# A change to a kernel

A Trainium2 kernel in raw Bass. Each change is traced through the code before it is run; then its result is given, and at the end why.

## The inputs

From the reference program:

~~~python
kernel_name = 'mk_vit_tower_d2_tok_img1024_r4_a0db8c'
~~~

The reference program's inputs, by name, type and shape:

~~~text
x: float32 [16, 3, 96, 96]
L0_tok_W_lin: float32 [256, 768]
L0_tok_b_lin: float32 [256]
L0_tok_class_token: float32 [1, 1, 256]
L0_tok_position_embeddings: float32 [1, 37, 256]
L0_attn_norm1_w: float32 [256]
L0_attn_norm2_w: float32 [256]
L0_attn_g_wq: float32 [256, 256]
L0_attn_g_kv_down: float32 [256, 64]
L0_attn_g_k_up: float32 [64, 64]
L0_attn_g_v_up: float32 [64, 64]
L0_attn_g_wo: float32 [256, 256]
L0_attn_l_wq: float32 [256, 256]
L0_attn_l_wk: float32 [256, 64]
L0_attn_l_wv: float32 [256, 64]
L0_attn_l_wo: float32 [256, 256]
L0_ffn_gate_w: float32 [32, 256]
L0_ffn_gate_bias: float32 [32]
L0_ffn_expert_gate: float32 [32, 128, 256]
L0_ffn_expert_up: float32 [32, 128, 256]
L0_ffn_expert_down: float32 [32, 256, 128]
L0_ffn_shared_gate: float32 [256, 256]
L0_ffn_shared_up: float32 [256, 256]
L0_ffn_shared_down: float32 [256, 256]
L1_attn_qkv_w: float32 [768, 256]
L1_attn_qkv_b: float32 [768]
L1_attn_out_w: float32 [256, 256]
L1_attn_out_b: float32 [256]
L1_ffn_w1: float32 [1024, 256]
L1_ffn_b1: float32 [1024]
L1_ffn_w2: float32 [256, 1024]
L1_ffn_b2: float32 [256]
~~~

## The kernel

This version passes the check below. Parts that the changes do not touch are left out, as marked.

~~~python
from contextlib import ExitStack
import concourse.bass as bass
from concourse import mybir
B = 16
PATCH, GRID = 16, 6
S = GRID * GRID + 1
T = B * S
D = 256
P = 128
C = D // P
KT = 3 * PATCH * PATCH // P
HEADS, KVH, HD = 16, 4, 16
# ... lines 13 to 16 left out
PAIRS = B // 2
# ... lines 18 to 21 left out
G4 = HEADS // KVH
# ... lines 23 to 70 left out
def program(nc, x, w_lin, consts, consts_bf, vecs, g_wq, g_down, g_k, g_v, g_wo, l_wq, l_wk, l_wv, l_wo,
# ... lines 72 to 74 left out
    with ExitStack() as ctx:
        def sb(name, shape, dt=f32):
            return ctx.enter_context(nc.sbuf_tensor(name, shape, dt))
        def sem(name):
            return ctx.enter_context(nc.semaphore(name))
# ... lines 80 to 93 left out
        OT = C * T
# ... lines 95 to 109 left out
        ars0 = sb("ars0", [P, T])
        var = sb("var", [P, T])
        nt = sb("nt", [P, T])
# ... lines 113 to 117 left out
        ot4 = region[:, 0:OT].rearrange("p (c t) -> p c t", c=C)
# ... lines 119 to 129 left out
        mx = sb("mx", [P, 2, HEADS])
        ot = sb("ot", [P, C, T])
        sig = sb("sig", [P, TT, EXPERTS])
        choice = sb("choice", [P, TT, EXPERTS])
        masked = sb("masked", [P, TT, EXPERTS])
        repl = sb("repl", [P, TT, EXPERTS])
        wts = sb("wts", [P, TT, EXPERTS])
        top = sb("top", [P, TT, GROUPS, 8])
        gsum = sb("gsum", [P, TT, GROUPS])
        grank = sb("grank", [P, TT, GROUPS])
        ahead = sb("ahead", [P, TT, GROUPS, 2 * GROUPS])
        wsum = sb("wsum", [P, TT])
        zeros = sb("zeros", [P, HALF], bf16)
        wtr = sb("wtr", [P, TT, EXPERTS])
        xh = sb("xh", [P, C, T], f32r)
        xl = sb("xl", [P, C, T], f32r)
        kt = [z[:] for z in (ars0, var)]
        dg = xl[:].rearrange("p c t -> p (c t)").rearrange("p (k h s) -> p k h s", k=2, h=HEADS)
        NRING = 4
        ring_all = km[:].rearrange("p c i t -> p (c i t)")
        ring = [ring_all[:, i * EW:(i + 1) * EW] for i in range(NRING)]
        split_all = sb("split_all", [P, 2 * NRING * EW], f32r)
        wh = [split_all[:, i * EW:(i + 1) * EW] for i in range(NRING)]
        wl = [split_all[:, (NRING + i) * EW:(NRING + i + 1) * EW] for i in range(NRING)]
        wb = sb("wb", [P, NRING, T])
        pairs_r = split_all[:, 0:P]
        PW = 2 * (T + D)
# ... lines 157 to 162 stand in the diff
                 [z[:].rearrange("p c t -> p (c t)") for z in (x0, sq)])]
        sg, gu, act = ra, rb, rt
        ah = sb("ah", [P, 2, HALF], f32r)
        al = sb("al", [P, 2, HALF], f32r)
        hidq = km[:].rearrange("p c i t -> p (c i t)").bitcast(bf16)[:, 0:FC * T].rearrange("p (c t) -> p c t", c=FC)
        xq = sq[:].rearrange("p c t -> p (c t)").bitcast(bf16)[:, 0:C * T].rearrange("p (c t) -> p c t", c=C)
        peak = sb("peak", [P, FC])
        pk = sb("pk", [P, 6])
        pk1 = sb("pk1", [P, 4])
        pkp = sb("pkp", [P, 2, PEAK_PARTS])
        scale = sb("scale", [P, 4])
        inv = sb("inv", [P, 4])
        sxw = sb("sxw", [P, 2])
        b1s = sb("b1s", [P, FC])
        eps = sb("eps", [P, 4])
        spare = sb("spare", [P, 16])
        rc = sb("rc", [P, G4 * S])
        omean = sb("omean", [P, C])
        outbc = sb("outbc", [P, C])
        outc_sb = w2_sb[:, 0:C * D].rearrange("p (c d) -> p c d", c=C)
        psum = ctx.enter_context(nc.psum_tensor("psum", [P, 8, 512], f32))
        ps = [psum[:, i, :] for i in range(8)]
        def const(name, rows=P):
            a, b = CONST_COLS[name]
            return cst[0:rows, a:b]
        def vector(name):
            a, b = VEC_COLS[name]
# ... lines 190 to 192 left out
        def half(hf):
            return slice(hf * HALF, (hf + 1) * HALF)
# ... lines 195 to 203 left out
        s_hx = sem("residuals_added")
# ... lines 205 to 220 left out
        s_var = sem("variance_summed")
        s_ars = sem("table_rsqrt_ready")
        s_xw = sem("tokens_weighted")
        s_xn = sem("normalised_ready")
        s_vread = sem("variance_ahead_of_the_experts_read")
        s_x0s = sem("attention_stream_normalised")
        s_x0 = sem("attention_stream_ready")
        s_lat = sem("latent_summed")
        s_latv = sem("latent_copied")
        s_proj = sem("qk_projected")
        s_qcp = sem("qk_copied")
        s_swap = sem("qk_rows_exchanged")
        s_rope = sem("rope_products_ready")
        s_rsum = sem("rope_summed")
        s_rscaled = sem("rope_scaled")
        s_qsq = sem("qk_squares_ready")
        s_qms = sem("qk_mean_square_summed")
        s_qars = sem("qk_table_rsqrt_ready")
        s_qars2 = sem("qk_table_rsqrt_squared")
        s_qk = sem("qk_ready")
        s_km = sem("key_variants_ready")
        s_kmv = sem("vector_key_variants_ready")
        s_vps = sem("values_projected")
        s_v = sem("values_copied")
        s_v0 = sem("first_values_of_an_attention_copied")
        s_s = sem("scores_summed")
# ... lines 247 to 252 stand in the diff
        s_wts = sem("weights_ready")
        s_wtr = sem("weights_transposed")
        s_wout = sem("weight_rows_stored")
        s_wb = [sem(f"weights_on_all_partitions{i}") for i in range(NRING)]
        s_xh = sem("token_high_parts_ready")
        s_xs = sem("tokens_split")
        s_wsh = sem("expert_high_parts_ready")
        s_wsl = sem("expert_low_parts_ready")
        s_g = sem("gate_summed")
        s_u = sem("up_summed")
        s_sg = sem("silu_ready")
        s_act = sem("weighted_activation_ready")
        s_ah = sem("activation_high_part_ready")
        s_alp = sem("shared_activation_low_part_ready")
        s_al = sem("activation_low_part_ready")
        s_down = sem("down_summed")
        s_outb = sem("output_bias_ready")
        s_wcen = sem("output_weights_centred")
        s_cb = sem("output_bias_in_the_centred_stream")
        s_wc = sem("centred_attention_projected")
        s_cp = sem("first_half_of_the_projection_copied")
        s_c0 = sem("first_half_of_the_centred_stream_ready")
        s_wu = sem("last_attention_projected")
        s_hn = sem("last_projection_copied")
        s_qkps = sem("last_qk_projected")
        s_qkev = sem("last_q_copied")
# ... lines 279 to 320 left out
        def _(sp):
# ... lines 322 to 325 left out
            sp.dma_start(nt[:, 0:NBF], consts_bf).then_inc(s_cst, 16)
# ... lines 327 to 342 left out
            sp.wait_ge(s_s, 2 * PAIRS)
# ... lines 344 to 350 left out
            def spread_weights(i, row):
                sp.dma_start(wb[:, i, :], row.broadcast_to([P, T])).then_inc(s_wb[i], 16)
# ... lines 353 to 380 left out
        def _(pool):
# ... lines 382 to 386 left out
            nc.gpsimd.memset(qt[:, :, T:TP], 0.0).then_inc(s_init, 1)
            nc.gpsimd.memset(e[:, :, EC:], 1.0).then_inc(s_init, 1)
            def norm_weighted(n, weight, factor):
                src = x0 if n == 1 else xc
                for hf in range(2):
                    if n == 1:
                        pool.wait_ge(s_x0, C * (hf + 1))
                    else:
                        pool.wait_ge(s_cent, chunk_count(n, hf, C - 1))
                    for c in range(C):
                        ins = nc.gpsimd.tensor_scalar(xn[:, c, half(hf)], src[:, c, half(hf)],
                                                      weight[:, c:c + 1], -0.5 * factor, ALU.mult, ALU.mult)
                    ins.then_inc(s_xw, 1)
            def rope_sums(a):
                for u in range(NPROJ):
                    n = a * NPROJ + u
                    pool.wait_ge(s_rope, n + 1)
                    if n >= 2:
                        pool.wait_ge(s_qk, n - 1)
                    nc.gpsimd.tensor_tensor(rt[:, u % 2, :], ra[:, u % 2, :], rb[:, u % 2, :], ALU.add)\
                        .then_inc(s_rsum, 1)
                    pool.wait_ge(s_rsum, n + 1)
                    pool.wait_ge(s_qars, n + 1)
                    nc.gpsimd.tensor_tensor(rt[:, u % 2, :], rt[:, u % 2, :], rs[:, u % 2, :], ALU.mult)\
                        .then_inc(s_rscaled, 1)
            own = [0]
            def link(ins):
# ... lines 414 to 440 stand in the diff
                    .then_inc(s_wsl, 1)
            def activation_low_part(n, j):
                pool.wait_ge(s_ah, n + 1)
                nc.gpsimd.tensor_tensor(al[:, j, :], act[:, j, :], ah[:, j, :].bitcast(f32), ALU.subtract)\
                    .then_inc(s_alp, 1)
            for i in range(3):
                low_part(i, i)
            activation_low_part(0, 0)
            low_part(3, 3)
            for n in range(1, 2 * SHARED):
                activation_low_part(n, n % 2)
            def quantise_piece(k):
                w, wq_ = ((w1_sb, w1q), (w2_sb, w2q))[k // WPIECES]
                cols = slice(k % WPIECES * WPIECE, (k % WPIECES + 1) * WPIECE)
                nc.gpsimd.tensor_scalar(w[:, cols], w[:, cols], inv[:, k // WPIECES:k // WPIECES + 1], ROUND,
                                        ALU.mult, ALU.add).then_inc(s_wqt, 1)
                pool.wait_ge(s_wqt, k + 1)
                nc.gpsimd.tensor_scalar(wq_[:].rearrange("p c n -> p (c n)")[:, cols], w[:, cols], 1.0, -ROUND,
                                        ALU.mult, ALU.add).then_inc(s_wq, 1)
            def clear_piece(k):
                cols = slice(k * VPIECE, (k + 1) * VPIECE)
                nc.gpsimd.memset(region[:, cols], 0.0).then_inc(s_vz, 1)
            for u in range(NRING, UNITS):
                low_part(u, u % NRING)
                k = u - NRING
                if k == 0:
                    pool.wait_ge(s_sc, 1)
# ... lines 468 to 470 left out
                elif k < 2 * WPIECES + VPIECES:
                    clear_piece(k - 2 * WPIECES)
            for p in range(PAIRS):
                pool.wait_ge(s_mx, p + 1)
                if p >= 2:
                    pool.wait_ge(s_s, 2 * PAIRS + p - 1)
# ... lines 477 to 486 left out
        def _(act_e):
# ... lines 488 to 496 left out
            for k in range(KT):
# ... lines 498 to 501 left out
                if k:
                    nc.scalar.activation(pw_hi[i], w_lin_sb[:, k, :], ACT.Copy).then_inc(s_pwh, 1)
                for hf in range(2) if k else (1,):
                    nc.scalar.activation(px_hi[i][:, half(hf)], patches[:, k, half(hf)], ACT.Copy).then_inc(s_pxh, 1)
# ... lines 506 to 512 left out
            def norm(n, eps_at=0):
# ... lines 514 to 519 left out
                for hf in range(2):
# ... lines 521 to 523 left out
                    nc.scalar.activation(nt[:, half(hf)], ars[:, half(hf)], ACT.Square).then_inc(s_ars, 1)
# ... lines 525 to 528 left out
            def stream_rsqrt(hf):
# ... lines 530 to 532 left out
                nc.scalar.activation(nt[:, half(hf)], ars[:, half(hf)], ACT.Square).then_inc(s_ars, 1)
            def layer_norm_scale(hf):
                act_e.wait_ge(s_xn, hf + 1)
                nc.scalar.activation(var[:, half(hf)], ps[2 + hf][:, 0:HALF], ACT.Identity, bias=eps[:, 0:1])
                nc.scalar.activation(ars0[:, half(hf)], ps[2 + hf][:, 0:HALF], ACT.Abs_reciprocal_sqrt,
                                     bias=eps[:, 0:1]).then_inc(s_ars, 1)
            def latent_copied(hf):
                act_e.wait_ge(s_lat, hf + 1)
                nc.scalar.activation(latent[:, half(hf)], ps[2 + hf][0:LAT, 0:HALF], ACT.Copy).then_inc(s_latv, 1)
            def key_variants(a, hf):
                act_e.wait_ge(s_qk, a * NPROJ + QK_UNITS.index((2, hf)) + 1)
                if a == 1:
                    act_e.wait_ge(s_s, PAIRS)
                for g in range(ACT_VARIANTS):
                    ins = nc.scalar.activation(km[:, 0, g, half(hf)], sq[:, 0, half(hf)], ACT.Copy,
                                               scale=const("onehot4")[:, g:g + 1])
                ins.then_inc(s_km, 1)
            def qk_units(a):
                for u in range(NPROJ + 1):
# ... lines 552 to 558 left out
                    if u < NPROJ:
# ... lines 560 to 562 left out
                        nc.scalar.activation(qcopy[:, u % 2, :], ps[PROJ_BANKS[u % 3]][:, 0:HALF], ACT.Copy)\
# ... lines 564 to 573 left out
                        act_e.wait_ge(s_qars, m + 1)
                        nc.scalar.activation(rs2[:, (u - 1) % 2, :], rs[:, (u - 1) % 2, :], ACT.Square)\
                            .then_inc(s_qars2, 1)
                    if u >= 2 and QK_UNITS[u - 2][0] == 2:
                        key_variants(a, QK_UNITS[u - 2][1])
            def last_query_variants(hf):
                for c in range(C):
                    for g in range(4):
                        ins = nc.scalar.activation(qvar[hf][c][:, g, :], qt[:, c, half(hf)], ACT.Copy,
                                                   scale=const("onehot4")[:, g:g + 1])
                ins.then_inc(s_qvar, 1)
            def second_values_copied(a):
                if a == 0:
                    act_e.wait_ge(s_vz, 1)
                act_e.wait_ge(s_vps, 2 * a + 2)
                for g in range(2):
                    rows = slice(64 * g, 64 * g + S)
                    ins = nc.scalar.activation(v4[rows, HB:B, :, g, :],
                                               ps[2][rows, :].rearrange("p (i h d) -> p i h d", i=HB, h=KVH),
                                               ACT.Copy)
                ins.then_inc(s_v, 1)
            def exponentials(a, p):
                n = a * PAIRS + p
                act_e.wait_ge(s_s, n + 1)
                if n >= 2:
                    act_e.wait_ge(s_o, n - 1)
                sb0 = score_bank(a, p)
# ... lines 601 to 611 stand in the diff
                    load_table(ACT.Abs_reciprocal_sqrt)
                    stream_squares(0)
                    stream_rsqrt(0)
                    stream_squares(1)
                qk_units(a)
                load_table(ACT.Exp)
                attention(a)
            def high_part(u, i, r, reused=True):
                act_e.wait_ge(s_ring[i], r * 16 + 16)
                if reused:
                    act_e.wait_ge(s_down, 2 * (u - NRING + 1))
                    act_e.wait_ge(s_wsl, u - NRING + 1)
                nc.scalar.activation(wh[i], ring[i], ACT.Copy).then_inc(s_wsh, 1)
            AHEAD = 2
            load_table(ACT.Abs_reciprocal_sqrt)
            for i in range(2):
                high_part(i, i, 0, False)
            norm(2)
            load_table(ACT.Sigmoid)
            for hf in range(2):
                act_e.wait_ge(s_xn, 4 + hf + 1)
                nc.scalar.activation(xh[:, :, half(hf)], xn[:, :, half(hf)], ACT.Copy, scale=-0.5).then_inc(s_xh, 1)
                if hf == 0:
                    high_part(2, 2, 0, False)
            act_e.wait_ge(s_log, 1)
            nc.scalar.activation(sig[:].rearrange("p t n -> p (t n)"), ps[6][:, 0:TT * EXPERTS], ACT.Sigmoid, scale=-0.5)\
                .then_inc(s_sig, 1)
            load_table(ACT.Silu)
            def expert_unit(n, j, gate, bank=4):
# ... lines 641 to 643 left out
                nc.scalar.activation(ah[:, j, :], act[:, j, :], ACT.Copy).then_inc(s_ah, 1)
# ... lines 645 to 647 left out
            def rounded(n):
                act_e.wait_ge(s_act, n + 1)
                nc.scalar.activation(ah[:, n % 2, :], act[:, n % 2, :], ACT.Copy).then_inc(s_ah, 1)
# ... lines 651 to 681 left out
            def experts_copied(hf):
                act_e.wait_ge(s_down, 2 * UNITS - 2 + 2 * hf)
                nc.scalar.activation(h[:, 0, half(hf)], ps[hf][:, 0:HALF], ACT.Copy).then_inc(s_h, 1)
# ... lines 685 to 688 left out
            def rsqrt_of_half(hf):
# ... lines 690 to 692 left out
                nc.scalar.activation(nt[:, half(hf)], ars[:, half(hf)], ACT.Square).then_inc(s_ars, 1)
# ... lines 694 to 711 left out
            def last_values_copied(b):
                act_e.wait_ge(s_vps, 4 + b + 1)
                for j in range(2):
                    rows = slice(64 * j, 64 * j + S)
                    ins = nc.scalar.activation(v16[rows, 4 * b:4 * b + 4, :, j, :],
                                               ps[VALUE_BANKS[b]][rows, :].rearrange("p (i h d) -> p i h d", i=4, h=HEADS // 2),
                                               ACT.Copy, scale=-0.5)
# ... lines 719 to 722 left out
            def last_rsqrt(hf):
# ... lines 724 to 726 left out
                nc.scalar.activation(nt[:, half(hf)], ars[:, half(hf)], ACT.Square).then_inc(s_ars, 1)
# ... lines 728 to 735 left out
            for p in range(PAIRS - 1):
# ... lines 737 to 742 left out
            nc.scalar.activation(rt[:], psum[:, 2:4, 0:HALF], ACT.Copy).then_inc(s_cp, 1)
            exponentials(2, PAIRS - 1)
# ... lines 745 to 755 left out
            nc.scalar.activation(xn[:, :, half(1)], xn[:, :, half(1)], ACT.Copy, bias=ROUND, scale=inv[:, 2:3])\
# ... lines 757 to 769 left out
            for ch in range(ACT_CHUNKS):
                nc.scalar.activation(hid[:, ch, :], hid[:, ch, :], ACT.Copy, bias=ROUND, scale=inv[:, 3:4])\
# ... lines 772 to 776 left out
        def _(dve):
# ... lines 778 to 790 left out
            def norm_apply(n, count, eps_at=0, halves=range(2)):
                for hf in halves:
                    dve.wait_ge(s_ars, count + hf + 1)
                    t, y = nt[:, half(hf)], ars[:, half(hf)]
# ... lines 795 to 813 left out
            def scales_of(k, n, bank, count, factor=1.0, parts=1):
# ... lines 815 to 820 left out
                return nc.vector.reciprocal(inv[:, k:k + n], scale[:, k:k + n])
# ... lines 822 to 837 left out
                        nc.vector.tensor_tensor(images(ra[:, u % 2, :]), images(ps[PROJ_BANKS[u % 3]][:, 0:HALF]), cos,
                                                ALU.mult).then_inc(s_rope, 1)
                    if u == NPROJ:
                        first_values_copied(a)
                    if u >= 1:
                        w, k = u - 1, (u - 1) % 2
                        dve.wait_ge(s_qars2, n)
                        t = ps[MEAN_BANKS[w]][:, 0:HALF]
                        link(nc.vector.scalar_tensor_tensor(t, t, eps[:, 2:3], rs2[:, k, :], ALU.add, ALU.mult))
                        dve.wait_ge(s_rscaled, n)
                        j, hf = QK_UNITS[w]
                        dst = qt[:, j, half(hf)] if j < 2 else sq[:, 0, half(hf)]
                        ins = nc.vector.scalar_tensor_tensor(dst, t, -3.0, rt[:, k, :], ALU.add, ALU.mult)
                        ins.then_inc(s_qk, 1)
                    if u in (QK_UNITS.index((2, 0)) + 2, NPROJ):
                        hf = u // NPROJ
                        for g in range(ACT_VARIANTS, 4):
                            ins = nc.vector.tensor_scalar(km[:, 0, g, half(hf)], sq[:, 0, half(hf)],
                                                          const("onehot4")[:, g:g + 1], None, ALU.mult)
                        ins.then_inc(s_kmv, 1)
            def first_values_copied(a):
                if a == 0:
                    dve.wait_ge(s_vz, 1)
                dve.wait_ge(s_vps, 2 * a + 1)
                for g in range(2):
                    rows = slice(64 * g, 64 * g + S)
# ... lines 864 to 875 stand in the diff
                                        rc[:].rearrange("p (b c s) -> p b c s", b=2, c=C), ALU.mult).then_inc(s_on, 1)
            def normalise_outputs(p):
                n = 2 * PAIRS + p
                dve.wait_ge(s_o, n + 1)
                bank = ps[p % 2]
                dve.wait_ge(s_on, n)
                link(nc.vector.reciprocal(rc[:], bank[:, G4 * S:2 * G4 * S]))
                nc.vector.tensor_tensor(ot[:, :, 2 * p * S:2 * (p + 1) * S].rearrange("p c (b s) -> p b c s", b=2),
                                        bank[:, 0:G4 * S].rearrange("p (b c s) -> p b c s", b=2, c=C),
                                        rc[:].rearrange("p (b c s) -> p b c s", b=2, c=C), ALU.mult).then_inc(s_on, 1)
            def stream_added(hf):
                dve.wait_ge(s_wo, hf + 1)
                dve.wait_ge(s_x0s, hf + 1)
                for c in range(C):
                    nc.vector.tensor_tensor(x0[:, c, half(hf)], x0[:, c, half(hf)], ps[2 - 2 * hf + c][:, 0:HALF], ALU.add)\
                        .then_inc(s_x0, 1)
            nc.vector.memset(zeros[:], 0.0).then_inc(s_zero, 1)
            for k in range(KT):
                i = k % PATCH_SLOTS
                if k == 0:
                    dve.wait_ge(s_x[0], 32)
                    nc.vector.tensor_copy(pw_hi[0], w_lin_sb[:, 0, :]).then_inc(s_pfirst, 1)
                    nc.vector.tensor_copy(px_hi[0][:, half(0)], patches[:, 0, half(0)]).then_inc(s_pfirst, 1)
                    dve.wait_ge(s_pfirst, 1)
                else:
                    dve.wait_ge(s_pwh, k)
                nc.vector.tensor_tensor(pw_lo[i], w_lin_sb[:, k, :], pw_hi[i].bitcast(f32), ALU.subtract).then_inc(s_pwl, 1)
                for hf in range(2):
                    if k == 0 and hf == 0:
                        dve.wait_ge(s_pfirst, 2)
                    else:
                        dve.wait_ge(s_pxh, 2 * k + hf)
                    nc.vector.tensor_tensor(px_lo[i][:, half(hf)], patches[:, k, half(hf)],
                                            px_hi[i][:, half(hf)].bitcast(f32), ALU.subtract).then_inc(s_pxl, 1)
            dve.wait_ge(s_cst, 48)
            nc.vector.tensor_copy(cstb[:], nt[:, 0:NBF]).then_inc(s_init, 1)
            link(nc.vector.tensor_tensor(posb[:].rearrange("p c s -> p (c s)"), vector("pos"), vector("base"),
                                         ALU.add))
            for hf in range(2):
                dve.wait_ge(s_tok, hf + 1)
                for c in range(C):
                    ins = nc.vector.tensor_tensor(
                        h[:, c, half(hf)].rearrange("p (b s) -> p b s", s=S),
                        ps[2 * c + hf][:, 0:HALF].rearrange("p (b s) -> p b s", s=S),
                        bc(posb[:, c, :].unsqueeze(1), [P, HB, S]), ALU.add)
                ins.then_inc(s_h, 1)
            centre(0)
            norm_apply(0, 0, 1)
            for a in range(2):
# ... lines 925 to 933 stand in the diff
                    weight_peak(0, 0)
                    weight_peak(0, 1)
                    norm_apply(1, 4, 2, (0,))
                    dve.wait_ge(s_obias, 2)
                    nc.vector.tensor_tensor(outbc[:], outb[:], bc(ps[7][:, 4:5], [P, C]), ALU.subtract).then_inc(s_outb, 1)
                    stream_added(1)
                    weight_peak(0, 2)
# ... lines 941 to 948 stand in the diff
                    for m in range(C):
                        y = h[:, m, half(hf)]
                        ins = nc.vector.tensor_tensor(y, y, ps[4 + 2 * m + hf][:, 0:HALF], ALU.add)
                    ins.then_inc(s_h, 1)
                    if hf == 0:
                        weight_peak(1, 1)
                        weight_peak(1, 2)
            centre(2)
            weight_peak(1, 3)
            weight_peaks()
            norm_apply(2, 6)
            for hf in range(2):
                dve.wait_ge(s_xh, hf + 1)
                nc.vector.scalar_tensor_tensor(xl[:, :, half(hf)], xn[:, :, half(hf)], -0.5,
                                               xh[:, :, half(hf)].bitcast(f32), ALU.mult, ALU.subtract).then_inc(s_xs, 1)
            dve.wait_ge(s_pkb, 1)
            nc.vector.tensor_reduce(pk1[:, 0:2], ps[7][:, 0:2 * P].rearrange("p (n c) -> p n c", n=2), AX.X, ALU.max)\
                .then_inc(s_pkr, 1)
            def shared_product(n, j):
                dve.wait_ge(s_sg, n + 1)
                dve.wait_ge(s_u, n + 1)
                nc.vector.tensor_tensor(act[:, j, :], sg[:, j, :], ps[5 + 2 * j][:, 0:HALF], ALU.mult).then_inc(s_act, 1)
            dve.wait_ge(s_sig, 1)
            bias = bc(vector("gate_bias").unsqueeze(1), [P, TT, EXPERTS])
            link(nc.vector.tensor_tensor(choice[:], sig[:], bias, ALU.add))
            for t in range(TT):
                for g in range(GROUPS):
# ... lines 976 to 1010 left out
            link(nc.vector.reciprocal(wsum[:], wsum[:]))
# ... lines 1012 to 1018 left out
            nc.vector.reciprocal(inv[:, 0:2], scale[:, 0:2]).then_inc(s_sc, 1)
# ... lines 1020 to 1047 left out
            for j in range(2):
                nc.vector.tensor_tensor(act[:, j, :], ps[4 + 2 * j][:, 0:HALF], wb[:, 2, half(j)], ALU.mult).then_inc(s_act, 1)
# ... lines 1050 to 1055 left out
            nc.vector.tensor_tensor(act[:, 0, :], ps[5][:, 0:HALF], wb[:, 3, half(0)], ALU.mult).then_inc(s_act, 1)
            dve.wait_ge(s_sg, 8)
            nc.vector.tensor_tensor(gu[:, 1, :], ps[7][:, 0:HALF], wb[:, 3, half(1)], ALU.mult).then_inc(s_mulc, 1)
# ... lines 1059 to 1065 left out
            with dve.Fori(1, UNITS // NRING) as r:
                for i in range(NRING):
                    dve.wait_ge(s_wb[i], r * 16 + (16 if i >= SHARED else 0))
                    for j in range(2):
                        expert_unit(r * (2 * NRING) + (2 * i + j), j, ps[6 + j][:, 0:HALF], wb[:, i, half(j)])
            for u in range(UNITS - 2, UNITS):
                dve.wait_ge(s_wb[u % NRING], u // NRING * 16)
            def row_of(n):
                u, hf = LAST_UNITS[n]
                return wb[:, u % NRING, half(hf)]
# ... lines 1076 to 1120 left out
            for p in range(PAIRS + 2):
                if p < PAIRS:
# ... lines 1123 to 1133 left out
            for hf in range(2):
                dve.wait_ge(s_ars, 10 + hf + 1)
                t, y = nt[:, half(hf)], ars[:, half(hf)]
# ... lines 1137 to 1182 left out
        def _(pe):
# ... lines 1184 to 1256 left out
            def row_scores(p):
                pe.wait_ge(s_kvar, p // (PAIRS // 2) + 1)
# ... lines 1259 to 1270 left out
            def scores(a, p):
                n = a * PAIRS + p
# ... lines 1273 to 1282 left out
                else:
                    pe.wait_ge(s_dg, p + 1)
                    pe.wait_ge(s_qvar, p // (PAIRS // 2) + 1)
                    if p >= 1:
                        pe.wait_ge(s_e, n)
                    for gp in range(2):
                        mm(ps[b0 + gp][0:ROWS, 0:HALFPOS * S], pairs_r[:, 0:ROWS],
                           dg[:, p % 2, gp * HALFPOS:(gp + 1) * HALFPOS, :].rearrange("p h s -> p (h s)"),
                           True, False)
                if a == 2:
                    hf = p // (PAIRS // 2)
                    for b in range(2):
                        for c in range(C):
                            cols = slice((2 * b + c) * 2 * S, (2 * b + c + 1) * 2 * S)
                            for r in range(2):
                                rows = slice(64 * r, 64 * r + 64)
                                for g in range(2):
                                    ins = mm(ps[b0 + r][64 * g:64 * g + S, cols].rearrange("p (v s) -> p v s", v=2),
                                             kt[c][rows, image(2 * p + b)],
                                             qvar[hf][c][rows, g:4:2, image(2 * p + b - hf * HB)], False, True)
                    ins.then_inc(s_s, 1)
                    return
                for b in range(2):
                    for kl in range(2):
                        at = (2 * b + kl) * C * S
                        for kp in range(2):
                            for gp in range(2):
                                cols, rows = image(2 * p + b), slice(64 * kp, 64 * kp + 64)
                                ins = mm(ps[b0 + kp][64 * gp:64 * gp + S, at:at + C * S].rearrange("p (c s) -> p c s", c=C),
                                         km[rows, 0, 2 * gp + kl, cols], qt[rows, :, cols], False, True)
                ins.then_inc(s_s, 1)
            def grouped_values(a, p):
# ... lines 1315 to 1321 stand in the diff
                        mm(ps[1 - p % 2][VP * kv:VP * (kv + 1), b * C * S:(b + 1) * C * S],
                           v4[0:ROWS, 2 * p + b, kv, :, :].rearrange("p g d -> p (g d)"),
                           ex[:, kv // 2, b, kv % 2, :], True, True)
                for kv in range(KVH):
                    ins = mm(ps[1 - p % 2][VP * kv:VP * (kv + 1), G4 * S:2 * G4 * S].rearrange("p (b n) -> p b n", b=2),
                             const("pair_ones", ROWS), ex[:, kv // 2, :, kv % 2, :], True, True)
                ins.then_inc(s_o, 1)
            def weighted_values(p):
                pe.wait_ge(s_e, 2 * PAIRS + p + 1)
                if p >= 2:
                    pe.wait_ge(s_on, 2 * PAIRS + p - 1)
                ex = e[0:ROWS, p % 2, 0:EC].rearrange("p (r b c v n) -> p r b c v n", r=2, b=2, c=C, v=2)
                for b in range(2):
                    for c in range(C):
                        for j in range(4):
                            mm(ps[p % 2][VP * j:VP * (j + 1), (2 * b + c) * S:(2 * b + c + 1) * S],
                               v16[0:ROWS, 2 * p + b, 4 * c + j, :, :].rearrange("p g d -> p (g d)"),
                               ex[:, j // 2, b, c, j % 2, :], True, True)
                for j in range(4):
                    ins = mm(ps[p % 2][VP * j:VP * (j + 1), G4 * S:2 * G4 * S].rearrange("p (b c n) -> p b c n", b=2, c=C),
                             const("pair_ones", ROWS), ex[:, j // 2, :, :, j % 2, :], True, True)
                ins.then_inc(s_o, 1)
            def project_grouped(a, hf):
                pe.wait_ge(s_wo_w, 16 * (a + 1))
                pe.wait_ge(s_on, a * PAIRS + PAIRS // 2 * (hf + 1))
                for m in range(C):
                    bank = 2 - 2 * hf + m if a == 0 else 4 + 2 * m + hf
                    for c in range(C):
                        ins = mm(ps[bank][:, 0:HALF], wo_sb[:, c, m * P:(m + 1) * P],
                                 ot4[:, c, half(hf)], c == 0, c == C - 1)
                ins.then_inc(s_wo, 1)
            def stream_variance(hf):
                for c in range(C):
                    pe.wait_ge(s_sq, C * hf + c + 1)
                    ins = mm(ps[2 + hf][:, 0:HALF], const("mean"), sq[:, c, half(hf)], c == 0, c == C - 1)
                ins.then_inc(s_var, 1)
            def centred_projection(m):
                for c in range(C):
                    ins = mm(ps[2 + m][:, 0:HALF], outc_sb[:, c, m * P:(m + 1) * P], ot[:, c, half(0)], c == 0, c == C - 1)
                if m == C - 1:
                    ins.then_inc(s_wc, 1)
            def seed_projection(m):
                mm(ps[4 + m][:, 0:HALF], const("ident"), xc[:, m, half(1)], True, False)
            def add_projection(m, quarter):
                for c in range(C):
                    ins = mm(ps[4 + m][:, quarter * QUARTER:(quarter + 1) * QUARTER], outc_sb[:, c, m * P:(m + 1) * P],
                             ot[:, c, HALF + quarter * QUARTER:HALF + (quarter + 1) * QUARTER], False, c == C - 1)
                if quarter == 1:
                    ins.then_inc(s_wc, 1)
            def plain_projection(hf):
                for m in range(C):
                    for c in range(C):
                        ins = mm(ps[2 * hf + m][:, 0:HALF], outw_sb[:, c, m * P:(m + 1) * P], ot[:, c, half(hf)],
                                 c == 0, c == C - 1)
                ins.then_inc(s_wu, 1)
# ... lines 1377 to 1391 left out
            def attention(a):
                for p in range(PAIRS + 1):
                    if p == 1:
                        pe.wait_ge(s_rope, NPROJ * (a + 1))
                    if p == PAIRS // 2:
                        half_ready(a, 1)
                    if p < PAIRS:
                        scores(a, p)
                    if p >= 1:
# ... lines 1401 to 1408 left out
                        if p == 1 + PAIRS // 2:
                            pe.wait_ge(s_v, a + 1)
                        if p == PAIRS and a == 0:
                            project_grouped(0, 0)
                        grouped_values(a, p - 1)
            def last_value_sums(b, images=range(4)):
                if b >= 2:
                    pe.wait_ge(s_v, 2 + b - 1)
                for i in images:
                    at = (4 * b + i) * S
                    for k in range(C):
                        for j in range(2):
                            wv = qkv_sb[:, k, 2 * D:3 * D].rearrange("p (h g d) -> p h g d", g=2, d=HD)[:, :, j, :]
                            ins = mm(ps[VALUE_BANKS[b]][64 * j:64 * j + 64, i * P:(i + 1) * P]
                                     .rearrange("p (h d) -> p h d", d=HD),
                                     xn[:, k, at:at + 64], wv, k == 0, k == C - 1)
                if images[-1] == 3:
                    ins.then_inc(s_vps, 1)
            def last_attention():
                pe.wait_ge(s_qkev, 3)
                row_scores(0)
                pe.wait_ge(s_kev, 4)
                for b in range(2):
                    last_value_sums(b)
                row_scores(1)
                pe.wait_ge(s_qkev, 4)
                pe.wait_ge(s_kmr, 1)
                scores(2, 0)
                for p in range(PAIRS):
                    if p + 2 < PAIRS:
                        row_scores(p + 2)
                    if p in (PAIRS - 3, PAIRS - 2):
                        pe.wait_ge(s_v, 2 + p - 2)
                        pe.wait_ge(s_wcen, 2)
                        pe.wait_ge(s_on, 2 * PAIRS + PAIRS // 2)
                        centred_projection(p - (PAIRS - 3))
                    if p < 4:
                        last_value_sums(2 + p // 2, (2 * (p % 2),))
                    if p + 1 < PAIRS:
                        scores(2, p + 1)
                    if p < 4:
                        last_value_sums(2 + p // 2, (2 * (p % 2) + 1,))
                    if p % 2 == 0:
                        pe.wait_ge(s_v, 2 + p // 2 + 1)
                    weighted_values(p)
                    if p == PAIRS - 2:
                        pe.wait_ge(s_mx, PAIRS)
                        pe.wait_ge(s_cb, 2)
                        seed_projection(0)
                seed_projection(1)
                pe.wait_ge(s_on, 3 * PAIRS - 2)
                add_projection(0, 0)
                pe.wait_ge(s_sq, 2 * C + 1)
                for c in range(C):
                    ins = mm(ps[6][:, 0:HALF], const("mean"), sq2[:, c, :], c == 0, c == C - 1)
                ins.then_inc(s_var, 1)
                add_projection(1, 0)
                pe.wait_ge(s_on, 3 * PAIRS)
                for m in range(C):
                    add_projection(m, 1)
                for c in range(C):
                    pe.wait_ge(s_sq, 2 * C + 2 + c)
                    ins = mm(ps[7][:, 0:HALF], const("mean"), rs2[:, c, :], c == 0, c == C - 1)
                ins.then_inc(s_var, 1)
                plain_projection(0)
                pe.wait_ge(s_cp, 1)
                plain_projection(1)
            def peaks_spread(k, n, bank, count):
                pe.wait_ge(s_pk, count)
                for q in range(n):
                    ins = mm(ps[bank][:, q * P:(q + 1) * P], pk[:, k + q:k + q + 1].broadcast_to([P, P]), const("ident"),
                             True, True)
                ins.then_inc(s_pkb, 1)
            pe.wait_ge(s_zero, 1)
            keep_busy(7, START_BUSY, zeros[:, 0:P], zeros[:, 0:HALF])
            for k in range(KT):
                i = k % PATCH_SLOTS
                if k:
                    pe.wait_ge(s_pwh, k)
                for hf in range(2):
                    if k == 0 and hf == 0:
                        pe.wait_ge(s_pfirst, 2)
                    else:
                        pe.wait_ge(s_pxh, 2 * k + hf)
                    for c in range(C):
                        mm(ps[2 * c + hf][:, 0:HALF], pw_hi[i][:, c * P:(c + 1) * P], px_hi[i][:, half(hf)], k == 0, False)
                pe.wait_ge(s_pwl, k + 1)
# ... lines 1496 to 1797 left out
~~~

## The check

Each version is built for the chip and then run in the instruction-level simulator with its race detector on. The run must end, and the outputs must be finite and agree with the reference within bounds. A version can fail by a data race, a semaphore race, a deadlock, NaN or inf, wrong values, a read of memory that it has not written, or a refusal by the build. The simulator fills memory that was never written with NaN and refuses most reads of bytes that still belong to an earlier tile. The race detector takes semaphore waits and drains, with what follows from them, as order. Queue order serves between TensorE's matmuls and transposes, except in the row-tile case below; on another engine it does not order a compute instruction's write after an earlier compute instruction's read, whatever the distance. It also counts as data races, when nothing orders them, two engines on one PSUM bank and 32-partition quadrant, reads included; two matmuls from different row tiles of one tiling mode into one bank and quadrant; and two Pool instructions in which different Q7 cores both read or both write the same 16 partitions, the cores being counted from each operand's start partition. A wait on an engine's compute instruction covers its earlier compute instructions. Most reads of SBUF or PSUM bytes last written under another tensor's name are refused, padding included.

## Change 1, to the kernel above

~~~diff
--- before.py
+++ after.py
@@ -157,6 +157,8 @@
         pslot = [split_all[:, i * PW:(i + 1) * PW] for i in range(PATCH_SLOTS)]
         px_hi, px_lo = [s_[:, 0:T] for s_ in pslot], [s_[:, T:2 * T] for s_ in pslot]
         pw_hi, pw_lo = [s_[:, 2 * T:2 * T + D] for s_ in pslot], [s_[:, 2 * T + D:PW] for s_ in pslot]
+        SLOTS = 4
+        rcs, nums = [wb[:, j, :].rearrange("p (k n) -> p k n", k=SLOTS) for j in range(2)]
         wb_flat = wb[:].rearrange("p r t -> p (r t)")
         qvar = [[z.rearrange("p (g t) -> p g t", g=4) for z in zs] for zs in
                 ([wb_flat[:, c * C * T:(c + 1) * C * T] for c in range(C)],
@@ -247,6 +249,8 @@
         s_e = sem("exponentials_ready")
         s_o = sem("outputs_summed")
         s_on = sem("outputs_normalised")
+        s_rc = sem("reciprocal_sums_ready")
+        s_num = sem("unnormalised_outputs_copied")
         s_wo = sem("attention_projected")
         s_log = sem("router_logits_summed")
         s_sig = sem("router_scores_ready")
@@ -414,27 +418,53 @@
                 own[0] += 1
                 ins.then_inc(s_pool_own, 1)
                 pool.wait_ge(s_pool_own, own[0])
-            def layer_norm_stream(hf):
+            def normalise_grouped(a, p):
+                n = a * PAIRS + p
+                pool.wait_ge(s_rc, a * (PAIRS - 1) + p + 1)
+                pool.wait_ge(s_num, a * (PAIRS - 1) + p + 1)
+                nc.gpsimd.tensor_tensor(ot4[:, :, 2 * p * S:2 * (p + 1) * S].rearrange("p c (b s) -> p b c s", b=2),
+                                        nums[:, p % SLOTS, :].rearrange("p (b c s) -> p b c s", b=2, c=C),
+                                        rcs[:, p % SLOTS, :].rearrange("p (b c s) -> p b c s", b=2, c=C), ALU.mult)\
+                    .then_inc(s_on, 1)
+            def stream_newton(hf):
                 pool.wait_ge(s_ars, 2 + hf + 1)
                 y, v, t = ars0[:, half(hf)], var[:, half(hf)], nt[:, half(hf)]
                 link(nc.gpsimd.tensor_tensor(t, v, y, ALU.mult))
                 link(nc.gpsimd.tensor_tensor(t, t, y, ALU.mult))
+            def stream_factor(hf):
+                y, t = ars0[:, half(hf)], nt[:, half(hf)]
                 link(nc.gpsimd.tensor_scalar(t, t, -0.5, 1.5, ALU.mult, ALU.add))
                 link(nc.gpsimd.tensor_tensor(t, t, y, ALU.mult))
+            def stream_product(hf):
+                t = nt[:, half(hf)]
                 nc.gpsimd.tensor_tensor(x0[:, :, half(hf)], xc[:, :, half(hf)],
                                         t.unsqueeze(1).broadcast_to([P, C, HALF]), ALU.mult).then_inc(s_x0s, 1)
             pool.wait_ge(s_tok, 2)
             norm_weighted(0, vector("norm1"), (1.0 + RMS_EPS) ** -0.5)
             nc.gpsimd.memset(region[:, OT:OT + V4], 0.0).then_inc(s_vz, 1)
             rope_sums(0)
-            for hf in range(2):
-                layer_norm_stream(hf)
+            stream_newton(0)
+            normalise_grouped(0, 0)
+            stream_factor(0)
+            normalise_grouped(0, 1)
+            stream_product(0)
+            normalise_grouped(0, 2)
+            stream_newton(1)
+            normalise_grouped(0, 3)
+            stream_factor(1)
+            normalise_grouped(0, 4)
+            normalise_grouped(0, 5)
+            normalise_grouped(0, 6)
+            stream_product(1)
             norm_weighted(1, vector("norm2"), 1.0)
             rope_sums(1)
-            for hf in range(2):
-                for c in range(C):
+            for p in range(PAIRS - 1):
+                normalise_grouped(1, p)
+                if p < 2 * C:
+                    hf, c = p // C, p % C
                     ins = nc.gpsimd.tensor_tensor(h[:, c, half(hf)], h[:, c, half(hf)], x0[:, c, half(hf)], ALU.add)
-                ins.then_inc(s_hx, 1)
+                    if c == C - 1:
+                        ins.then_inc(s_hx, 1)
             def low_part(u, i):
                 pool.wait_ge(s_wsh, u + 1)
                 nc.gpsimd.tensor_tensor(wl[i], ring[i], wh[i].bitcast(f32), ALU.subtract)\
@@ -601,11 +631,20 @@
                 nc.scalar.activation(e[0:ROWS, p % 2, 0:EC].rearrange("p (k n) -> p k n", k=2),
                                      psum[0:ROWS, sb0:sb0 + 2, 0:HALFPOS * S], ACT.Exp,
                                      scale=HD ** -0.5 * (0.25 if a < 2 else 1.0)).then_inc(s_e, 1)
+            def outputs_copied(a, p):
+                n = a * PAIRS + p
+                act_e.wait_ge(s_o, n + 1)
+                if n >= SLOTS:
+                    act_e.wait_ge(s_on, n - SLOTS + 1)
+                nc.scalar.activation(nums[:, p % SLOTS, :], ps[1 - p % 2][:, 0:G4 * S], ACT.Copy).then_inc(s_num, 1)
             def attention(a):
                 for p in range(PAIRS):
                     if p == 2:
                         second_values_copied(a)
+                    if p >= 2:
+                        outputs_copied(a, p - 2)
                     exponentials(a, p)
+                outputs_copied(a, PAIRS - 2)
             norm(0, eps_at=1)
             for a in range(2):
                 if a == 1:
@@ -864,12 +903,16 @@
                     ins = nc.vector.tensor_copy(v4[rows, 0:HB, :, g, :],
                                                 ps[3][rows, :].rearrange("p (i h d) -> p i h d", i=HB, h=KVH))
                 ins.then_inc(s_v0, 1)
-            def normalise_grouped(a, p):
+            def reciprocal_sums(a, p):
                 n = a * PAIRS + p
                 dve.wait_ge(s_o, n + 1)
+                if n >= SLOTS:
+                    dve.wait_ge(s_on, n - SLOTS + 1)
+                nc.vector.reciprocal(rcs[:, p % SLOTS, :], ps[1 - p % 2][:, G4 * S:2 * G4 * S]).then_inc(s_rc, 1)
+            def normalise_last(a):
+                p, n = PAIRS - 1, (a + 1) * PAIRS - 1
+                dve.wait_ge(s_o, n + 1)
                 bank = ps[1 - p % 2]
-                if n >= 1:
-                    dve.wait_ge(s_on, n)
                 link(nc.vector.reciprocal(rc[:], bank[:, G4 * S:2 * G4 * S]))
                 nc.vector.tensor_tensor(ot4[:, :, 2 * p * S:2 * (p + 1) * S].rearrange("p c (b s) -> p b c s", b=2),
                                         bank[:, 0:G4 * S].rearrange("p (b c s) -> p b c s", b=2, c=C),
@@ -925,9 +968,9 @@
                 qk_units(a)
                 if a == 0:
                     for p in range(PAIRS - 1):
-                        normalise_grouped(0, p)
+                        reciprocal_sums(0, p)
                     stream_added(0)
-                    normalise_grouped(0, PAIRS - 1)
+                    normalise_last(0)
                     dve.wait_ge(s_obias, 1)
                     nc.vector.tensor_tensor(outb[:], ps[6][:, 0:C], vector("out_b"), ALU.add).then_inc(s_outb, 1)
                     dve.wait_ge(s_ffw, 32)
@@ -941,8 +984,9 @@
                     weight_peak(0, 3)
                     weight_peak(1, 0)
                     continue
-                for p in range(PAIRS):
-                    normalise_grouped(1, p)
+                for p in range(PAIRS - 1):
+                    reciprocal_sums(1, p)
+                normalise_last(1)
                 for hf in range(2):
                     dve.wait_ge(s_wo, 2 + hf + 1)
                     dve.wait_ge(s_hx, hf + 1)
@@ -1315,7 +1359,8 @@
                 n = a * PAIRS + p
                 pe.wait_ge(s_e, n + 1)
                 if p >= 2:
-                    pe.wait_ge(s_on, n - 1)
+                    pe.wait_ge(s_rc, a * (PAIRS - 1) + p - 1)
+                    pe.wait_ge(s_num, a * (PAIRS - 1) + p - 1)
                 ex = e[0:ROWS, p % 2, 0:EC].rearrange("p (k b l n) -> p k b l n", k=2, b=2, l=2)
                 for b in range(2):
                     for kv in range(KVH):
~~~

### Trace

1. The diff, hunk by hunk.
 - Views: `SLOTS = 4`; `rcs`, `nums` are `wb[:, 0, :]` and `wb[:, 1, :]`, each seen as 4 slots of T/4 columns.
 - Semaphores: `s_rc`, `s_num` are new.
 - Pool: gains `normalise_grouped` (reads `nums`, `rcs`, writes `ot4`, increments `s_on`). The layer norm splits into `stream_newton`, `stream_factor`, `stream_product`, interleaved with it. The `s_hx` sums are interleaved too.
 - ACT: gains `outputs_copied`, reading columns 0:G4*S of `ps[1 - p % 2]` into `nums`.
 - DVE: `reciprocal_sums` for p = 0..6, reading columns G4*S:2*G4*S of the same bank into `rcs`; `normalise_last` for p = 7.
 - PE: `grouped_values` waits on `s_rc` and `s_num` instead of `s_on`.

2. Shapes. S = 37, T = 592, G4 = 4, so G4*S = 148 and 4 * 148 = 592 = T: the rearrangement is exact. The multiply's right side is 2 * 2 * 37 = 148 per partition, and `ot4[:, :, 2*p*S:2*(p+1)*S]` is 2 * 74 = 148. Pool's operands are all SBUF (`region`, `wb`), which its lack of PSUM access requires. ACT and DVE read PSUM and write SBUF, which is legal. No SBUF is added.

3. Who writes `nums` and `rcs` before they are read? Pool waits `s_rc` and `s_num` at `a * (PAIRS - 1) + p + 1`. For a=0, p=0 that is 1, for a=0, p=6 it is 7, for a=1, p=0 it is 8, and for a=1, p=6 it is 14. Each is incremented 7 times per attention, by one engine. The counts agree, and both writes go through the name `wb`.

4. Slot reuse. The writers wait `s_on >= n - SLOTS + 1`. For n = 4 that is 1, the Pool read of slot 0 at p=0. For n = 6 it is 3. For a=1, p=0 (n = 8) it is 5, where slot 0 was last read by a=0, p=4. `project_grouped(0, 1)` waits `s_on` 8, and the stream for attention 1 follows from it through `s_wo`, `s_x0` and `norm_weighted(1, ...)`. All eight increments are therefore in before n = 8. Closed for the slots.

5. PSUM reuse by PE. `grouped_values(a, p)` with p >= 2 writes the bank used at p - 2, and waits `s_rc` and `s_num` for `a * 7 + p - 1`. At a=0, p=2 that is 1 and 1, so both readers of pair 0 are done. At p=7 it is 6 and 6, covering pair 5. PE against either reader is ordered. At a=1, p=0 no wait against attention 0's pair readers is needed beyond what joined `s_on` 8.

6. Are the two readers of one bank ordered against each other? Pair 0 of a=0, bank `ps[1]`:
 - DVE: `dve.wait_ge(s_o, n + 1)` is `s_o >= 1`, then `nc.vector.reciprocal(rcs[:, p % SLOTS, :], ps[1 - p % 2][:, G4 * S:2 * G4 * S])`. Since n < 4, there is no `s_on` wait.
 - ACT: `act_e.wait_ge(s_o, n + 1)` is `s_o >= 1`, then the activation from `ps[1 - p % 2][:, 0:G4 * S]`, also without an `s_on` wait.
 Both read all 128 partitions of `ps[1]`, in columns 148:296 and 0:148. The 2 KiB bank holds 512 fp32 values, so the columns differ but the bank and all four quadrants are the same. The Trainium skill, on its PSUM page, says that ScalarE and VectorE reads of one bank and quadrant at once raise a collision, disjoint columns and read against read included, and give wrong data. The check also counts such a pair as a race.

7. Could some indirect wait order them? ACT does the copy of pair 0 in its iteration p=2, after `second_values_copied(0)` (waiting `s_vz` 1 and `s_vps` 2) and `exponentials(0, 1)` (waiting `s_s` 2). Those come from Pool and PE. PE first waits on `s_rc` at `grouped_values(0, 2)`, whose `s_e` wait of 3 needs `exponentials(0, 2)`, which ACT issues after this copy. So no chain from DVE's reciprocal reaches ACT first. In the other direction, `reciprocal_sums` waits on neither `s_num` nor anything after the copy. The pair is unordered.

8. A middle pair, a=0, p=4: both wait `s_o >= 5` and `s_on >= 1`. The latter is satisfied by pair 0's multiply and orders nothing about bank `ps[1]` for pair 4. The last pair of this kind, a=1, p=6: both wait `s_o >= 15` and `s_on >= 11`. Again neither waits on the other. The finding repeats for all 14 pairs. Pair 7 has one reader, as `normalise_last` does both reads on DVE, with `link` between the reciprocal and its use.

9. `s_on` is now incremented by Pool and, for pair 7, by DVE. For a=0 the wait for 4 in `project_grouped(0, 0)` stands before `grouped_values(0, 7)`, hence before DVE's increment. The wait for 8 takes the full total. Both close. For a=1, `project_grouped(1, 0)` waits `s_on >= 12`. `reciprocal_sums(1, 6)` guarantees only 11, meaning Pool pairs 0..2. PE's pair 7 needs `s_rc` and `s_num` of 13, not Pool's pair 3. DVE's increment for pair 7 could then make 12 while Pool's pair 3 is unwritten. The call that places `project_grouped(1, 0)` is left out, so its position relative to pair 7 is not settled. If it comes after, this is a semaphore race, later in the program than step 6.

10. Pool ordering for deadlock. `normalise_grouped(0, 0)` comes after `rope_sums(0)` and `stream_newton(0)`, which waits `s_ars` 3. Calls of `layer_norm_scale` are left out. The old Pool stream had the same wait, but nothing in attention depended on it then except `stream_added`. Now ACT's copy for n = 4 needs `s_on` 1, hence `s_ars` 3. `layer_norm_scale(hf)` reads `ps[2 + hf]`, while `second_values_copied` and `first_values_copied` use banks 2 and 3 for values, which suggests it runs before attention 0. The printed lines show no cycle.
 DVE's `stream_added(0)` needs `s_x0s` 1, given after Pool's pair 1 and before anything DVE still owes. No cycle there either.

11. The `s_hx` split: at p = 1, `hf, c = 0, 1` increments, and at p = 3 the second does, so it reaches 2 as before. DVE reads `h` after waiting `s_hx`, and Pool's adds do not wait on that DVE work. Closed.

12. Weighing: the ACT and DVE reads of one PSUM bank and the same quadrants have no order from the first pair of attention 0 on, whatever the schedule. The possible `s_on` semaphore race in attention 1 is later and rests partly on a hidden call. The forecast is a data race of the bank-conflict kind, met first between `outputs_copied(0, 0)` and `reciprocal_sums(0, 0)`.

Verdict before the run: it fails with a data race (chance of passing: 3 in 100).

### Result

The version failed with a data race.

~~~text
PsumBankConflict: PSUM bank conflict (core 0): Activation READ(psum) and the earlier DVE READ(psum) both use PSUM bank 1, partitions 0-31, and nothing orders them: the earlier instruction is DVE instruction #68 and engine Activation is only synchronized with DVE instructions through #63.
Prior Instruction I-1295 : DVE Reciprocal wait:S[outputs_summed]>=1 out=[dt.float32@wb_set:[[2368, 128], [1, 148]]] in=[dt.float32@psum_set+660:[[4096, 128], [1, 148]]]  update:S[reciprocal_sums_ready]++1
Current Instruction I-654 : ACT Activation wait:S[outputs_summed]>=1 out=[dt.float32@wb_set+592:[[2368, 128], [1, 148]]] in=[dt.float32@psum_set+512:[[4096, 128], [1, 148]], 0, 1, 0] func=ActivationFunctionType.Copy  update:S[unnormalised_outputs_copied]++1
~~~

## Trying a fix

Step 6 found it: I-1295, pair 0's DVE reciprocal, and I-654, ACT's copy, read bank 1 after only `s_o` 1. ACT must wait for the matching `s_rc` count. Step 9's mixed `s_on` increments need `normalise_last` to follow Pool's seven.

~~~diff
--- before.py
+++ after.py
@@ -633,4 +633,5 @@
                                      scale=HD ** -0.5 * (0.25 if a < 2 else 1.0)).then_inc(s_e, 1)
             def outputs_copied(a, p):
+                act_e.wait_ge(s_rc, a * (PAIRS - 1) + p + 1)
                 n = a * PAIRS + p
                 act_e.wait_ge(s_o, n + 1)
@@ -912,4 +913,5 @@
             def normalise_last(a):
                 p, n = PAIRS - 1, (a + 1) * PAIRS - 1
+                dve.wait_ge(s_on, n)
                 dve.wait_ge(s_o, n + 1)
                 bank = ps[1 - p % 2]
~~~

Each ACT copy now follows its own pair's reciprocal, with counts 1 to 14, and PE already waits for both before reusing the bank. DVE's last increments follow Pool's, at 7 and 15, so `s_on` 12 cannot be met early. The reciprocal never waits for its own copy, and Pool's seven multiplies need nothing from `normalise_last`, so no printed cycle appears. The remaining risk is a left-out use of `wb`, `nt` or `s_on`. Chance of passing: 80 in 100.

The patched version passed the check.

The pass confirms that ACT's `s_rc` wait removes the reported fault and that the two waits bring no deadlock; the patched version was not run on a chip. The patch cures the fault and gives up the overlap of a pair's two reads. The wait in `normalise_last` was not tested alone. Where the try says "need", it rests on the left-out position of `project_grouped(1, 0)`, so that need is likely, not shown.

## Why change 1 failed

The rule that decides the case comes from the message and the Trainium skill's PSUM page: different engines on one bank and 32-partition quadrant must be kept apart, reads included. A chip is harmed whenever the two reads overlap in time: colliding readers mostly get wrong data. Before the change, `normalise_grouped` made both reads on DVE, so no second engine read the bank.

The trace in hindsight. The forecast before the run was right. Steps 6 and 7 decided it, and both hold.

Step 10 infers from bank use, not from a printed call, that `layer_norm_scale` runs early. The patched version keeps the Pool order and only adds waits, so its pass bears out that this order does not deadlock.

Step 9 leaves the `s_on` doubt open, because the call of `project_grouped(1, 0)` is left out. Its count holds: 8 + 3 Pool increments plus DVE's one make 12. The failing run stopped earlier, and the patched version already orders DVE's increment after Pool's, so no run shows whether the race was there.

To carry over. When a change puts two different engines on one PSUM bank and 32-partition quadrant, reads included, check that a wait or a chain of waits puts one access after the other; disjoint columns and a shared wait on the matmul do not order them.
